# A change to a kernel

A Trainium2 kernel in Tile. Each change is traced through the code before it is run; then its result is given, and at the end why.

## The kernel

This version passes the check below. Parts that the changes do not touch are left out, as marked.

~~~python
from contextlib import ExitStack
import concourse.bass as bass
import concourse.tile as tile
from concourse import mybir
from concourse.masks import make_identity
from concourse._compat import with_exitstack
F32 = mybir.dt.float32
F32R = mybir.dt.float32r
BF16 = mybir.dt.bfloat16
I32 = mybir.dt.int32
AF = mybir.ActivationFunctionType
OP = mybir.AluOpType
AX = mybir.AxisListType
ENG = mybir.EngineType
PSUM = bass.MemoryType.PSUM
DRAM = bass.MemoryType.DRAM
P = 128
T = 4
Q = 19
STEP = 25
BIG = 4096
CAP = 64
EPS = 1e-5
LOWEST = -3.4028234663852886e38
def bcast_rows(ap, n):
    return bass.AP(tensor=ap.tensor, offset=ap.offset, ap=[[0, P], [1, n]])
@with_exitstack
def tile_gps_layer(ctx: ExitStack, tc: tile.TileContext, a, out):
    nc = tc.nc
    x, src, dst = a["x"], a["src"], a["dst"]
    N, D = x.shape
    E = src.shape[0]
    F = a["W0_0"].shape[1]
    NE, _, FE = a["W1e"].shape
    DC, FC, EC = D // P, F // P, FE // P
    H = 8
    DK = D // H
    NB = -(-(N + 1) // P)
    NGRP = -(-NB // T)
    J = NB + 1
    W = D + 1
    GW = (0, W)
    def rows_of(b):
        return min(P, N - b * P)
    def blocks(g):
        return range(g * T, min(NB, g * T + T))
    def load_rows(tiles, bs, queue):
        whole = [b for b in bs if rows_of(b) == P]
        if whole:
            queue.dma_start(
                tiles[:, :len(whole)],
                x[whole[0] * P:(whole[-1] + 1) * P, :].rearrange("(t p) d -> p t d", p=P))
        for i, b in enumerate(bs):
            if (r := rows_of(b)) < P:
                nc.vector.memset(tiles[:, i], 0.0)
                if r > 0:
                    queue.dma_start(tiles[:r, i], x[b * P:b * P + r, :])
    const = ctx.enter_context(tc.tile_pool(name="const", bufs=1))
    dram = ctx.enter_context(tc.tile_pool(name="dram", bufs=1, space=DRAM))
    xnT_d = dram.tile([P, DC, NB * P], F32, name="xnT_d")
    btab = dram.tile([NB * P, D], F32, name="btab")
    rdeg_d = dram.tile([NB * P], F32, name="rdeg_d")
    adjd = dram.tile([NGRP, P, NB, T * P], BF16, name="adjd")
    b1row = dram.tile([NE * FE], F32, name="b1row")
    tab = dram.tile([NB * P, W], F32, name="tab")
    corr = dram.tile([(NB + 1) * P, W], F32, name="corr")
    ident = const.tile([P, P], F32, name="ident")
    make_identity(nc, ident)
    ones = const.tile([P, P], F32, name="ones")
    nc.vector.memset(ones, 1.0)
    onesb = const.tile([P, P], BF16, name="onesb")
    nc.vector.memset(onesb, 1.0)
    eps = const.tile([P, 1], F32, name="eps")
    nc.vector.memset(eps, EPS)
    jmp = const.tile([P, P], I32, name="jmp")
    nc.gpsimd.iota(jmp, pattern=[[1, P]], base=0, channel_multiplier=-1)
    after = const.tile([P, P], BF16, name="after")
    nc.vector.tensor_scalar(after, jmp, 0.0, None, op0=OP.is_gt)
    before = const.tile([P, P], F32, name="before")
    nc.vector.tensor_scalar(before, jmp, 0.0, None, op0=OP.is_lt)
    spool_ctx = tc.tile_pool(name="sent", bufs=1, side="right")
    spool = spool_ctx.__enter__()
    sent = spool.tile([P, NB, 2, D], F32R, name="sent")
    ppool_ctx = tc.tile_pool(name="place", bufs=1, side="right")
    ppool = ppool_ctx.__enter__()
    iota_i = ppool.tile([P, P], I32, name="iota_i")
    nc.gpsimd.iota(iota_i, pattern=[[1, P]], base=0, channel_multiplier=0)
    iota1 = ppool.tile([P, P], BF16, name="iota1")
    nc.vector.tensor_scalar(iota1, iota_i, 1.0, None, op0=OP.add)
    place = ppool.tile([P, NB, J, 2], BF16, name="place")
    iota2 = ppool.tile([P, P, 2], BF16, name="iota2")
    nc.vector.tensor_copy(iota2, iota1[:, :, None].to_broadcast([P, P, 2]))
    deg = const.tile([P, NB], F32, name="deg")
    rdeg = const.tile([P, NB], F32, name="rdeg")
    misfit = const.tile([1, 1], I32, name="misfit")
    wmix = const.tile([P, DC, D], F32, name="wmix")
    bsumb = const.tile([P, D], F32, name="bsumb")
    with ExitStack() as p1:
        w1 = p1.enter_context(tc.tile_pool(name="wmix", bufs=1))
        pr = p1.enter_context(tc.tile_pool(name="pr", bufs=3, space=PSUM))
        pl_ = p1.enter_context(tc.tile_pool(name="pl", bufs=2, space=PSUM))
        pt1 = p1.enter_context(tc.tile_pool(name="pt1", bufs=2, space=PSUM))
        pgm = p1.enter_context(tc.tile_pool(name="pgm", bufs=1, space=PSUM))
        NP = -(-NB // 2)
        full = max(d for d in range(1, P + 1) if E % d == 0)
        PER = E // full
        CS = PER // STEP
        with ExitStack() as samples:
            sp = samples.enter_context(tc.tile_pool(name="samples", bufs=1))
            dsts = sp.tile([P, PER], I32, name="dsts")
            nc.sync.dma_start(dsts[:full], dst.rearrange("(p k) -> p k", k=PER))
            smf = sp.tile([P, CS], F32, name="smf")
            nc.vector.tensor_copy(smf[:full], dsts[:full].rearrange("p (c s) -> p c s", s=STEP)[:, :, 0])
            edge_i = sp.tile([P, NB], I32, name="edge_i")
            nc.gpsimd.iota(edge_i, pattern=[[P, NB]], base=0, channel_multiplier=0)
            edge = sp.tile([P, NB], F32, name="edge")
            nc.vector.tensor_copy(edge, edge_i)
            less = sp.tile([P, NB, CS], F32, name="less")
            nc.vector.tensor_tensor(less[:full], smf[:full, None, :].to_broadcast([full, NB, CS]),
                                    edge[:full, :, None].to_broadcast([full, NB, CS]), op=OP.is_lt)
            cnt = sp.tile([P, NB], F32, name="cnt")
            nc.vector.tensor_reduce(cnt[:full], less[:full], AX.X, OP.add)
            pb = pt1.tile([P, 512], F32, name="tp")
            nc.tensor.matmul(pb[:1, :NB], ones[:full, :1], cnt[:full], start=True, stop=True)
            begin_f = sp.tile([1, NB], F32, name="begin_f")
            nc.vector.tensor_scalar(begin_f, pb[:1, :NB], -1.0, float(STEP), op0=OP.add, op1=OP.mult)
            begin = w1.tile([1, NB], I32, name="begin")
            nc.vector.tensor_scalar(begin, begin_f, 0.0, float(E - Q * P), op0=OP.max, op1=OP.min)
            row_i = sp.tile([P, NP, Q, 2], I32, name="row_i")
            nc.gpsimd.iota(row_i, pattern=[[2, NP], [0, Q], [1, 2]], base=0, channel_multiplier=0)
            row = w1.tile([P, NP, Q, 2], BF16, name="row")
            nc.vector.tensor_copy(row, row_i)
            bsum = bsumb[:1]
            rowb = sp.tile([1, 3, D], F32, name="rowb")
# ... lines 135 to 137 left out
        wk = p1.enter_context(tc.tile_pool(name="work1", bufs=2))
        sm = p1.enter_context(tc.tile_pool(name="small", bufs=2))
        jdx_i = w1.tile([P, J, 2], I32, name="jdx_i")
        nc.gpsimd.iota(jdx_i, pattern=[[1, J], [0, 2]], base=64, channel_multiplier=0)
        jdx = w1.tile([P, J, 2], BF16, name="jdx")
        nc.vector.tensor_copy(jdx, jdx_i)
        mark = w1.tile([P, P], BF16, name="mark")
        nc.vector.tensor_scalar(mark, jmp, 0.0, float(BIG), op0=OP.is_equal, op1=OP.mult)
        nc.vector.tensor_add(mark, mark, after)
        wkv = w1.tile([P, DC, 2 * D], F32, name="wkv")
        nc.scalar.dma_start(wkv, a["WkvT"].rearrange("(c p) f -> p c f", p=P))
        bkv = w1.tile([1, 2 * D], F32, name="bkv")
        nc.scalar.dma_start(bkv, a["bkv"].rearrange("(o f) -> o f", o=1))
        wq = w1.tile([P, DC, D], F32, name="wq")
        nc.scalar.dma_start(wq, a["Wq"].rearrange("(c p) f -> p c f", p=P))
        wfc = w1.tile([P, DC, D], F32, name="wfc")
        nc.scalar.dma_start(wfc, a["WfcT"].rearrange("(c p) f -> p c f", p=P))
        bq = w1.tile([P, DC], F32, name="bq")
        nc.scalar.dma_start(bq, a["bq"])
        XB = 2
        xns = [w1.tile([P, T, W], F32, name=f"xn{k}") for k in range(XB)]
        for xn in xns:
            nc.vector.memset(xn[:, :, D:], 1.0)
        fits = w1.tile([P, NP, Q, 2], BF16, name="fits")
        gram = pgm.tile([P, 512], F32, name="gram")
        nc.vector.memset(fits[:1], 0.0)
        zeros = fits[:1].rearrange("p a q r -> p (a q r)")
        nc.tensor.matmul(gram[:, :2 * W - P], zeros[:, :P], zeros[:, :2 * W - P], start=True, stop=False)
        eds = w1.tile([P, NP, 2, 2, Q], I32, name="eds")
        if NB % 2:
            nc.vector.memset(eds[:, NP - 1, :, 1], 0)
        p1.enter_context(tc.manual_schedule(engines={ENG.PE, ENG.DVE, ENG.Activation, ENG.SP}))
        def load_nodes(g):
            load_rows(xns[g % XB][:, :, :D], blocks(g), nc.sync)
        def nodes(g):
# ... lines 173 to 175 left out
            st = wk.tile([P, T, nc.vector.BN_STATS_DIM], F32, name="st")
            mv = wk.tile([P, T, nc.vector.BN_AGGR_DIM], F32, name="mv")
# ... lines 178 to 183 left out
            sd = wk.tile([P, T], F32, name="sd")
            rs = wk.tile([P, T], F32, name="rs")
            off = wk.tile([P, T], F32, name="off")
# ... lines 187 to 200 left out
            xnT = wk.tile([P, DC, T * P], F32, name="xnT", bufs=1)
            for c in range(DC):
                tp = pt1.tile([P, T * P], F32, name="tp")
# ... lines 204 to 221 left out
        def load_edges(n):
            for _, w in zip(range(n), windows):
                at = nc.sync.value_load(begin[0:1, w:w + 1], min_val=0, max_val=E - Q * P)
                for k, e in enumerate((dst, src)):
                    nc.sync.dma_start(eds[:, w // 2, k, w % 2],
                                      e[bass.ds(at, Q * P)].rearrange("(p q) -> p q", q=Q))
        PB, PK = 2, 4
        NBAT = -(-NP // PB)
        facts, hots, ranks = {}, {}, {}
        def pairs(b, size):
            return slice(b * size, min(NP, b * size + size))
        def edges(k):
# ... lines 234 to 236 left out
            tmp = sm.tile([P, PK, 2, 2, Q], I32, name="tmp", bufs=1)
            blk = sm.tile([P, PK, 2, Q, 2], BF16, name="blk", bufs=1)
            loc = sm.tile([P, PK, 2, Q, 2], BF16, name="loc", bufs=1)
# ... lines 240 to 246 left out
            def flat(t):
                return t.rearrange("p a q r -> p a (q r)")
            def tile_(name, dt=BF16, **kw):
                return flat(sm.tile([P, PK, Q, 2], dt, name=name, **kw)[:, :n])
# ... lines 251 to 268 left out
            key = sm.tile([P, PK, Q, 2], BF16, name="key")
# ... lines 270 to 272 left out
            pay = sm.tile([P, PK, 2, Q, 2], BF16, name="pay")
# ... lines 274 to 281 left out
        def of_batch(b):
            k, i = divmod(b, PK // PB)
            n = min(PB, NP - b * PB)
            key, pay, *rest = facts[k]
            s = slice(i * PB, i * PB + n)
            return n, key[:, s], pay[:, s], *(t[:, s] for t in rest)
        QS = [(q, min(Q, q + 4)) for q in range(0, Q, 4)]
        def rank_of(b, m):
            hot, sofar = hots[b]
            i, (q0, q1) = m // len(QS), QS[m % len(QS)]
            pp = pr.tile([P, 4, J * 2], F32, name="rk")
# ... lines 293 to 303 left out
        def count(b):
            n, key, *_ = of_batch(b)
            hot = wk.tile([P, PB, Q, J, 2], BF16, name="hot")
# ... lines 307 to 312 left out
            sofar = wk.tile([P, PB, Q // 2, J * 2], BF16, name="sofar")
# ... lines 314 to 322 left out
        def assign(b):
            n, key, pay, mask, own, base = of_batch(b)
            hot, _ = hots[b]
            rank = sm.tile([P, PB, Q, 2], F32, name="rank")
# ... lines 327 to 332 left out
            def flat(t):
                return t.rearrange("p a q r -> p a (q r)")
            rk = flat(rank[:, :n])
            room = sm.tile([P, PB, Q, 2], F32, name="room")
# ... lines 337 to 344 left out
            slot = sm.tile([P, PB, Q, 2], BF16, name="slot")
            nc.vector.tensor_mul(flat(slot[:, :n]), rk, flat(fit))
            yield
            for i in range(n):
                routes = []
                for q0, q1 in QS:
                    nq = q1 - q0
                    route = wk.tile([P, 4, P, 2], BF16, name="route", bufs=7)
# ... lines 353 to 358 left out
                for q0, q1 in ((0, 8), (8, Q)):
                    carry = wk.tile([P, Q - 8, 2, J, 2], BF16, name="carry", bufs=3)
# ... lines 361 to 367 left out
                pl = pl_.tile([P, 2, 2, J], F32, name="rt")
# ... lines 369 to 386 left out
        def mixing():
# ... lines 388 to 390 left out
            gs, m1 = (x0[:, :DC * n].rearrange("p (c d) -> p c d", c=DC) for n in (W, D))
            vk = x0[:, DC * W:DC * W + D].rearrange("p (c k) -> p c k", c=DC)
            gk, plain = x1[:, :DC * D].rearrange("p (c d) -> p c d", c=DC), x1[:1, DC * D:DC * D + 2 * D]
            nc.scalar.copy(gs[:, 0], gram[:, :W])
            nc.scalar.copy(gs[:, 1, P:], gram[:, GW[1]:GW[1] + W - P])
            yield
            tp = pt1.tile([P, 512], F32, name="tp")
# ... lines 398 to 401 left out
            tp = pt1.tile([P, 512], F32, name="tp")
            nc.tensor.transpose(tp[:NE * EC, :P], b1p, ident)
            b1t = x0[:NE * EC, DC * W + D:DC * W + D + P]
            nc.scalar.copy(b1t, tp[:NE * EC, :P])
            nc.scalar.dma_start(b1row.rearrange("(k p) -> k p", p=P), b1t)
            yield
            for i in range(DC):
                pm = pt1.tile([P, 512], F32, name="tp")
# ... lines 410 to 414 left out
            pm = pt1.tile([P, 512], F32, name="tp")
# ... lines 416 to 427 left out
            for c in range(DC):
                cs = slice(c * P, (c + 1) * P)
                vs = slice(D + c * P, D + (c + 1) * P)
                pm = pt1.tile([P, 512], F32, name="tp")
# ... lines 432 to 441 left out
            for c in range(DC):
                pm = pt1.tile([P, 512], F32, name="tp")
# ... lines 444 to 447 left out
            for i in range(DC):
                pm = pt1.tile([P, 512], F32, name="tp")
# ... lines 450 to 454 left out
            pm = pt1.tile([P, 512], F32, name="tp")
# ... lines 456 to 462 left out
            pm = pt1.tile([P, 512], F32, name="tp")
            nc.tensor.matmul(pm[:, :D], ones[:1, :], bsum, start=True, stop=True)
            nc.scalar.copy(bsumb, pm[:, :D])
        def chained(*parts):
            for part in parts:
                yield from part
        EARLY = 2
# ... lines 470 to 502 left out
        kept = w1.tile([P, 1], F32, name="kept")
        nc.vector.tensor_reduce(kept, fits.rearrange("p a q r -> p (a q r)"), AX.X, OP.add)
        pm = pt1.tile([P, 512], F32, name="tp")
        nc.tensor.matmul(pm[:1, :1], ones[:, :1], kept, start=True, stop=True)
        nc.vector.tensor_scalar(misfit, pm[:1, :1], float(E), None, op0=OP.not_equal)
    wpool_ctx = tc.tile_pool(name="wgnn", bufs=1)
    wpool = wpool_ctx.__enter__()
    weights = {}
    for name in ("W0_0", "W1_0", "W0_1", "W1_1"):
        k, f = a[name].shape
        weights[name] = wpool.tile([P, k // P, f], F32, name="w" + name)
        nc.gpsimd.dma_start(weights[name], a[name].rearrange("(c p) f -> p c f", p=P))
    bh2 = wpool.tile([P, 2, FC], F32, name="bh2")
    nc.gpsimd.dma_start(bh2, a["bh"])
    bh = wpool.tile([P, FC], F32, name="bh")
    nc.gpsimd.tensor_add(bh, bh2[:, 0], bh2[:, 1])
    apool_ctx = tc.tile_pool(name="agg", bufs=1)
    apool = apool_ctx.__enter__()
    aggT = apool.tile([P, DC, NB * P], F32, name="aggT")
    degp = apool.tile([P, NB, NGRP], F32, name="degp")
    def products(pg, sums, adj, g, j):
        n = len(blocks(g))
        if j == 0:
            sums[g] = [pg.tile([P, T * P], F32, name=f"sum{c}") for c in range(DC)]
        for c in range(DC):
            for k in range(2):
                nc.tensor.matmul(sums[g][c][:, :n * P], sent[:, j, k, c * P:(c + 1) * P],
                                 adj[:, :n * P], start=(j == 0 and k == 0),
                                 stop=(j == NB - 1 and k == 1))
    steps = [(g, j) for g in range(NGRP) for j in range(NB)]
    def aggregate():
        with ExitStack() as s:
            hp = s.enter_context(tc.tile_pool(name="hots", bufs=4))
            ap = s.enter_context(tc.tile_pool(name="adj", bufs=4))
            pa = s.enter_context(tc.tile_pool(name="pa", bufs=4, space=PSUM))
            pg = s.enter_context(tc.tile_pool(name="pg", bufs=2, space=PSUM))
            s.enter_context(tc.manual_schedule(engines={ENG.PE, ENG.DVE, ENG.Activation}))
            hots, adjs, sums = {}, {}, {}
            def one_hots(t):
                g, j = steps[t]
                bs = blocks(g)
                n = len(bs)
                def compared(m, v0):
                    oh = hp.tile([P, m, P, 2], BF16, name=f"oh{m}")
                    nc.vector.tensor_tensor(
                        oh, iota2[:, None].to_broadcast([P, m, P, 2]),
                        place[:, j, v0:v0 + m, None, :].to_broadcast([P, m, P, 2]), op=OP.is_equal)
                    return oh
                hots[t] = (compared(n, bs[0]), compared(1, NB) if j in bs else None)
            def adjacency(t):
                g, j = steps[t]
                n = len(blocks(g))
                pt = pa.tile([P, T * P], F32, name="pt")
# ... lines 556 to 565 left out
                adj = ap.tile([P, T * P], F32R, name="adj")
# ... lines 567 to 569 left out
            def keep(t):
                g, j = steps[t]
                n = len(blocks(g))
                kept = ap.tile([P, T * P], BF16, name="kept")
                nc.vector.tensor_copy(kept[:, :n * P], adjs[t][:, :n * P].bitcast(F32))
                nc.sync.dma_start(adjd[g, :, j, :n * P], kept[:, :n * P])
            AH, AB = 3, 2
# ... lines 577 to 590 left out
    def aggregate_any(first_conv):
        CE = E // P
        with tc.If(nc.values_load(misfit[0:1, 0:1], min_val=0, max_val=1) == 1), ExitStack() as s:
            wk = s.enter_context(tc.tile_pool(name="any", bufs=1))
            pp = s.enter_context(tc.tile_pool(name="pany", bufs=1, space=PSUM))
            zero = wk.tile([P, W], F32, name="zero")
# ... lines 597 to 599 left out
            for b in range(NB):
                v = wk.tile([P, W], F32, name="v")
# ... lines 602 to 608 left out
            spare = wk.tile([P, 1], F32, name="spare")
            sp_i = wk.tile([P, 1], I32, name="sp_i")
            nc.gpsimd.iota(sp_i, pattern=[[0, 1]], base=NB * P, channel_multiplier=1)
            nc.vector.tensor_copy(spare, sp_i)
            def column(load):
                for k in range(2):
                    ix = wk.tile([P, 2], I32, name="ix")
                    load(ix, k)
                    rowsv = wk.tile([P, W], F32, name="rowsv")
# ... lines 618 to 620 left out
                    to = wk.tile([P, 1], F32, name="to")
                    nc.vector.tensor_copy(to, ix[:, 0:1])
                    dg = wk.tile([P, P], F32, name="dg")
                    nc.vector.tensor_scalar(dg, ident, to, None, op0=OP.mult)
                    pt = pp.tile([P, P], F32, name="pt")
                    nc.tensor.matmul(pt, ones, dg, start=True, stop=True)
                    same = wk.tile([P, P], F32, name="same")
                    nc.vector.tensor_scalar(same, pt, to, None, op0=OP.is_equal)
                    pm = pp.tile([P, W], F32, name="pm")
                    nc.tensor.matmul(pm, same, rowsv, start=True, stop=True)
                    earlier = wk.tile([P, P], F32, name="earlier")
                    nc.vector.tensor_mul(earlier, same, before)
                    seen = wk.tile([P, 1], F32, name="seen")
                    nc.vector.tensor_reduce(seen, earlier, AX.X, OP.max)
                    at = wk.tile([P, 1], F32, name="at")
# ... lines 636 to 638 left out
                    at_i = wk.tile([P, 1], I32, name="at_i")
                    nc.vector.tensor_copy(at_i, at)
                    cur = wk.tile([P, W], F32, name="cur")
# ... lines 642 to 648 left out
            def full_column(c):
                def load(ix, k):
                    for m, e in enumerate((dst, src) if k == 0 else (src, dst)):
                        nc.sync.dma_start(ix[:, m:m + 1],
                                          e[bass.ds(c * P, P)].rearrange("(p o) -> p o", o=1))
                return load
# ... lines 655 to 657 left out
                def load(ix, k):
                    nc.vector.memset(ix, N)
                    for m, e in enumerate((dst, src) if k == 0 else (src, dst)):
                        nc.sync.dma_start(ix[:E % P, m:m + 1],
                                          e[CE * P:].rearrange("(p o) -> p o", o=1))
                column(load)
            for b in range(NB):
                v = wk.tile([P, W], F32, name="v2")
                nc.sync.dma_start(v, corr[b * P:(b + 1) * P, :])
                if first_conv:
                    for c in range(DC):
                        pt = pp.tile([P, P], F32, name="pt")
# ... lines 670 to 672 left out
                else:
                    base = wk.tile([P, D], F32, name="base")
# ... lines 675 to 684 left out
    JL = 7
    lp_ctx = tc.tile_pool(name="reload", bufs=2, side="right")
    lp = lp_ctx.__enter__()
    with ExitStack() as p2:
        wk = p2.enter_context(tc.tile_pool(name="work2", bufs=2))
        ph = p2.enter_context(tc.tile_pool(name="ph", bufs=4, space=PSUM))
        py = p2.enter_context(tc.tile_pool(name="py", bufs=2, space=PSUM))
        p2.enter_context(tc.manual_schedule(engines={ENG.PE, ENG.DVE, ENG.Activation}))
        w = weights
        loads = {}
        def load_group(g):
            bs = blocks(g)
            cols = slice(bs[0] * P, (bs[-1] + 1) * P)
            xnT = wk.tile([P, DC, T * P], F32, name="xnT2")
            nc.sync.dma_start(xnT[:, :, :len(bs) * P], xnT_d[:, :, cols])
            loads[g] = xnT
# ... lines 701 to 703 left out
        pd = py.tile([P, 512], F32, name="pz")
        nc.tensor.transpose(pd[:NB, :P], rdeg, ident)
        rdT = wk.tile([P, T * P], F32, name="hT0", bufs=1)[:NB, :P]
        nc.vector.tensor_copy(rdT, pd[:NB, :P])
        nc.sync.dma_start(rdeg_d.rearrange("(b p) -> b p", p=P), rdT)
        for g in range(NGRP):
# ... lines 710 to 713 left out
            rd = wk.tile([P, T * P], F32, name="rd", bufs=1)
            nc.sync.dma_start(rd[:, :n * P], bcast_rows(rdeg_d[cols], n * P))
            bt = wk.tile([P, T, D], F32, name="bt", bufs=1)
# ... lines 717 to 719 left out
            pm = [ph.tile([P, 512], F32, name="mm") for _ in range(FC)]
# ... lines 721 to 728 left out
            hT = [wk.tile([P, T * P], F32, name=f"hT{f}", bufs=1) for f in range(FC)]
# ... lines 730 to 734 left out
            for i, b in enumerate(bs):
                ts = slice(i * P, (i + 1) * P)
                pb = py.tile([P, 512], F32, name="pb")
# ... lines 738 to 744 left out
                pz = py.tile([P, 512], F32, name="pz")
# ... lines 746 to 751 left out
    apool_ctx.__exit__(None, None, None)
    wpool_ctx.__exit__(None, None, None)
    aggregate_any(False)
    SPAN = NB * P + P
    TILES = (2 * N) // P + NE
    BLANK = NE * SPAN
    NOWHERE = 2 ** 13
    WT, WAIT, SUM, SD, MEAN, R = range(D, D + 6)
    lists = dram.tile([BLANK + P, R], F32, name="lists")
    waiting = dram.tile([NB * P, D], F32, name="waiting")
    sync = mybir.DependencyInfo(mybir.DependencyClass.Sync, mybir.DependencyReason.DATA)
    gc = ctx.enter_context(tc.tile_pool(name="gate", bufs=1))
    wg = gc.tile([P, DC, NE], F32, name="wg")
    nc.sync.dma_start(wg, a["Wg"].rearrange("(c p) e -> p c e", p=P))
    bg2 = gc.tile([P, 2, NE], F32, name="bg2")
    nc.sync.dma_start(bg2, bcast_rows(a["bgate"], 2 * NE).rearrange("p (k e) -> p k e", e=NE))
    bg = gc.tile([P, NE], F32, name="bg")
    nc.vector.tensor_add(bg, bg2[:, 0], bg2[:, 1])
    first = gc.tile([P, T, NE], F32, name="first")
    for e in range(NE):
        nc.vector.memset(first[:, :, e], float(NE - e))
    lowest = gc.tile([P, T, NE], F32, name="lowest")
    nc.vector.memset(lowest, LOWEST)
    home_i = gc.tile([P, NE], I32, name="home_i")
    nc.gpsimd.iota(home_i, pattern=[[SPAN, NE]], base=0, channel_multiplier=0)
    home = gc.tile([P, NE], F32, name="home")
    nc.vector.tensor_copy(home, home_i)
    tok_i = gc.tile([P, NB], I32, name="tok_i")
    nc.gpsimd.iota(tok_i, pattern=[[P, NB]], base=0, channel_multiplier=1)
    tok = gc.tile([P, NB], F32, name="tok")
    nc.vector.tensor_copy(tok, tok_i)
    blank = gc.tile([P, R], F32, name="blank")
    nc.vector.memset(blank, 0.0)
    zeroed = []
    for b in range(NB):
        zeroed.append(nc.sync.dma_start(waiting[b * P:(b + 1) * P, :], blank[:, :D]))
    nc.vector.memset(blank[:, WAIT:SUM + 1], float(NOWHERE))
    nc.sync.dma_start(lists[BLANK:, :], blank)
    ahead = gc.tile([P, NB + 1, NE], BF16, name="ahead")
    nc.vector.memset(ahead[:, 0], 0.0)
    plan = gc.tile([1, 2, P], I32, name="plan")
    ends = gc.tile([1, NE], I32, name="ends")
    we1 = ctx.enter_context(tc.tile_pool(name="wexp1", bufs=1))
    w1e = we1.tile([P, NE, DC, FE], F32, name="w1e")
    listed = []
    with ExitStack() as p3:
        wk = p3.enter_context(tc.tile_pool(name="work3", bufs=2))
        ap = p3.enter_context(tc.tile_pool(name="adj2", bufs=5))
        pg = p3.enter_context(tc.tile_pool(name="pg2", bufs=2, space=PSUM))
        ps = p3.enter_context(tc.tile_pool(name="ps3", bufs=2, space=PSUM))
        py = p3.enter_context(tc.tile_pool(name="py3", bufs=2, space=PSUM))
        p3.enter_context(tc.manual_schedule(engines={ENG.PE, ENG.DVE, ENG.Activation}))
        adjs, sums, loaded = {}, {}, {}
        def reload(t):
            g, j = steps[t]
            n = len(blocks(g))
            many = lp.tile([P, JL, T * P], BF16, name="many")
            nc.sync.dma_start(many[:, :, :n * P], adjd[g, :, j:j + JL, :n * P])
            loaded[g, j] = many
        def widen(t):
            g, j = steps[t]
            n = len(blocks(g))
            adj = ap.tile([P, T * P], F32R, name="adj2")
            from_ = loaded[g, j - j % JL][:, j % JL, :n * P]
            if t % 2:
                nc.scalar.copy(adj[:, :n * P], from_)
            else:
                nc.vector.tensor_copy(adj[:, :n * P], from_)
            adjs[t] = adj
        def gate(g):
            bs = blocks(g)
            n = len(bs)
            bt = wk.tile([P, T, D], F32, name="bt3")
            nc.sync.dma_start(
                bt[:, :n], btab[bs[0] * P:(bs[-1] + 1) * P, :].rearrange("(t p) d -> p t d", p=P))
            agT = wk.tile([P, DC, T * P], F32, name="agT")
            nc.vector.tensor_copy(agT[:, 0, :n * P], sums[g][0][:, :n * P])
            nc.scalar.copy(agT[:, 1, :n * P], sums[g][1][:, :n * P])
            yield
            yield
            st = wk.tile([P, T, nc.vector.BN_STATS_DIM], F32, name="st3")
            mv = wk.tile([P, T, nc.vector.BN_AGGR_DIM], F32, name="mv3")
            sd = wk.tile([P, T], F32, name="sd3")
            rs = wk.tile([P, T], F32, name="rs3")
            for i, b in enumerate(bs):
                pt = py.tile([P, 512], F32, name="py")
# ... lines 838 to 849 left out
            rows = wk.tile([P, T, 2, R], F32, name="rows")
# ... lines 851 to 858 left out
            yT = wk.tile([P, DC, T * P], F32, name="yT", bufs=1)
            for c in range(DC):
                tp = ps.tile([P, T * P], F32, name="tp")
# ... lines 862 to 867 left out
            lg = wk.tile([P, T, NE], F32, name="lg")
            pl = py.tile([P, 512], F32, name="py")
# ... lines 870 to 876 left out
            top = wk.tile([P, 2, T], F32, name="top")
            rank = wk.tile([P, 2, T], F32, name="rank")
            pick = wk.tile([P, 2, T, NE], F32, name="pick")
            l2 = wk.tile([P, T, NE], F32, name="l2")
# ... lines 881 to 896 left out
            gw = wk.tile([P, 2, T], F32, name="gw")
            ex = wk.tile([P, T], F32, name="ex")
            nc.vector.tensor_sub(ex[:, :n], top[:, 1, :n], top[:, 0, :n])
            nc.scalar.activation(ex[:, :n], ex[:, :n], AF.Exp)
            both = wk.tile([P, T, NE], BF16, name="both")
# ... lines 902 to 910 left out
            pr = py.tile([P, 512], F32, name="py")
# ... lines 912 to 922 left out
            at = wk.tile([P, T, NE], F32, name="at")
            nc.vector.tensor_tensor(at[:, :n], pr[:, :n * NE].rearrange("p (t e) -> p t e", e=NE),
                                    home[:, None, :].to_broadcast([P, n, NE]), op=OP.add)
            place_f = wk.tile([P, 2, T], F32, name="place_f")
            place_i = wk.tile([P, 2, T], I32, name="place_i")
# ... lines 928 to 933 left out
            late = wk.tile([P, 2, T], F32, name="late")
# ... lines 935 to 938 left out
            for k in range(2):
                for col, m in ((SUM, k), (WAIT, 1 - k)):
                    nc.vector.scalar_tensor_tensor(rows[:, :n, k, col], late[:, m, :n],
                                                   float(NOWHERE), tok[:, bs[0]:bs[-1] + 1],
                                                   op0=OP.mult, op1=OP.add)
# ... lines 944 to 956 left out
            if g < NE:
                nc.gpsimd.dma_start(w1e[:, g], a["W1e"][g].rearrange("(c p) f -> p c f", p=P))
        AH = 4
        running = iter(())
        for t in range(len(steps) + AH):
            if t < len(steps):
                if steps[t][1] % JL == 0:
                    reload(t)
                widen(t)
            next(running, None)
# ... lines 967 to 975 left out
        pn = py.tile([P, 512], F32, name="py")
# ... lines 977 to 985 left out
        til_i = wk.tile([P, NE], I32, name="til_i")
        nc.vector.tensor_scalar(til_i, pn[:, :NE], float(P - 1), None, op0=OP.add)
        nc.vector.tensor_scalar(til_i, til_i, 7, None, op0=OP.logical_shift_right)
        per = wk.tile([P, 2, NE], F32, name="per")
        nc.vector.memset(per[:, 0], 1.0)
        nc.vector.tensor_copy(per[:, 1], til_i)
        upto = wk.tile([P, NE], F32, name="upto")
        nc.vector.tensor_tensor_scan(upto, per[:, 1], ones[:, :NE], 0.0, op0=OP.add, op1=OP.mult)
        past = wk.tile([P, NE], F32, name="past")
        nc.vector.tensor_scalar(past, upto, tok[:, 0:1], None, op0=OP.is_le)
        nc.vector.tensor_mul(per, per, past[:, None, :].to_broadcast([P, 2, NE]))
        of = wk.tile([P, 2], F32, name="of")
        nc.vector.tensor_reduce(of, per, AX.X, OP.add)
        spec = wk.tile([P, 2], F32, name="spec")
# ... lines 1000 to 1005 left out
        diag = wk.tile([P, 2, P], F32, name="diag")
        nc.vector.tensor_tensor(diag, ident[:, None, :].to_broadcast([P, 2, P]),
                                spec[:, :, None].to_broadcast([P, 2, P]), op=OP.mult)
        pd = py.tile([P, 512], F32, name="py")
# ... lines 1010 to 1014 left out
    we = ctx.enter_context(tc.tile_pool(name="wexp", bufs=1, side="right"))
    w2e = we.tile([P, NE, EC, D], F32, name="w2e")
    for e in range(NE):
        queue = nc.sync if e % 2 else nc.scalar
        queue.dma_start(w2e[:, e], a["W2e"][e].rearrange("(c p) d -> p c d", p=P))
    b1c = we.tile([P, NE, FE], F32, name="b1c")
    nc.scalar.dma_start(b1c.rearrange("p e f -> p (e f)"), bcast_rows(b1row, NE * FE))
    b2c = we.tile([P, NE, D], F32, name="b2c")
    nc.sync.dma_start(b2c.rearrange("p e d -> p (e d)"), bcast_rows(a["b2e"], NE * D))
    with ExitStack() as p4:
        wk = p4.enter_context(tc.tile_pool(name="work4", bufs=4))
        pt4 = p4.enter_context(tc.tile_pool(name="pt4", bufs=2, space=PSUM))
        ph4 = p4.enter_context(tc.tile_pool(name="ph4", bufs=2, space=PSUM))
        po4 = p4.enter_context(tc.tile_pool(name="po4", bufs=2, space=PSUM))
        p4.enter_context(tc.manual_schedule(
            engines={ENG.PE, ENG.DVE, ENG.Activation, ENG.SP, ENG.Pool}))
        tiles, pre, hid, yTs, whose, outs = {}, {}, {}, {}, {}, {}
        stores = {}
        gots = [wk.tile([P, D], F32, name=f"got{k}", bufs=1) for k in range(4)]
        for got in gots:
            nc.vector.memset(got, 0.0)
        def load(t):
            at = nc.sync.value_load(plan[0:1, 1, t:t + 1], min_val=0, max_val=BLANK)
            row = wk.tile([P, R], F32, name="row", bufs=9)
            ld = nc.sync.dma_start(row, lists[bass.ds(at, P), :])
            for st in listed:
                tc.add_manual_dep(ld.ins, st.ins.name, sync, reason="lists are complete")
            tiles[t] = row
        def turn(t):
            row = tiles[t]
            tp = pt4.tile([P, DC, P], F32, name="tp4")
            for c in range(DC):
                nc.tensor.transpose(tp[:, c], row[:, c * P:(c + 1) * P], ident)
            yT = wk.tile([P, DC, P], F32, name="yT4")
            nc.scalar.copy(yT, tp)
            yTs[t] = yT
        def up(t):
            yT = yTs.pop(t)
            e, e2 = (q.value_load(plan[0:1, 0, t:t + 1], min_val=0, max_val=NE - 1)
                     for q in (nc.tensor, nc.vector))
            whose[t] = e, e2
            pm = ph4.tile([P, FE], F32, name="pm4")
            for c in range(DC):
                nc.tensor.matmul(pm, yT[:, c], w1e[:, bass.ds(e, 1), c, :].rearrange("p o f -> p (o f)"),
                                 start=(c == 0), stop=(c == DC - 1))
            hb = wk.tile([P, FE], F32, name="hb")
            nc.vector.tensor_add(hb, pm, b1c[:, bass.ds(e2, 1), :].rearrange("p o f -> p (o f)"))
            pre[t] = hb
        def hidden(t):
            hb = pre.pop(t)
            tp = ph4.tile([P, EC, P], F32, name="th4")
            for f in range(EC):
                nc.tensor.transpose(tp[:, f], hb[:, f * P:(f + 1) * P], ident)
            hT = wk.tile([P, EC, P], F32, name="hT4")
            nc.scalar.activation(hT, tp, AF.Relu)
            hid[t] = hT
        def down(t):
            hT, row = hid.pop(t), tiles[t]
            e, e2 = whose.pop(t)
            po = po4.tile([P, D], F32, name="po4")
# ... lines 1075 to 1077 left out
            res = wk.tile([P, D], F32, name="res", bufs=5)
            nc.vector.tensor_add(res, po, b2c[:, bass.ds(e2, 1), :].rearrange("p o d -> p (o d)"))
            at = wk.tile([P, 2], I32, name="at", bufs=5)
            nc.vector.tensor_copy(at, row[:, WAIT:SUM + 1])
            nc.scalar.mul(res, res, row[:, WT:WT + 1])
            outs[t] = res, at
            first_ = wk.tile([P, D], F32, name="first")
            nc.vector.scalar_tensor_tensor(first_, row[:, :D], row[:, SD:SD + 1], res, op0=OP.mult,
                                           op1=OP.add)
            nc.vector.tensor_scalar(first_, first_, row[:, MEAN:MEAN + 1], None, op0=OP.add)
            st = nc.gpsimd.indirect_dma_start(
                out=waiting, out_offset=bass.IndirectOffsetOnAxis(ap=at[:, 0:1], axis=0),
                in_=first_, in_offset=None, bounds_check=N - 1, oob_is_err=False)
            tc.declare_no_dep(st.ins, group="waiting", reason="every row is written once")
            tc.add_to_no_dep_group("waiting", st.ins)
            for zero in zeroed:
                tc.add_manual_dep(st.ins, zero.ins.name, sync, reason="zeros are written before")
            stores[t] = st
        def gather(t):
            ga = nc.gpsimd.indirect_dma_start(
                out=gots[t % 4], out_offset=None, in_=waiting,
                in_offset=bass.IndirectOffsetOnAxis(ap=outs[t][1][:, 1:2], axis=0),
                bounds_check=N - 1, oob_is_err=False)
            tc.declare_no_dep(ga.ins, group="waiting", reason="only rows of lists before")
            tc.add_to_no_dep_group("waiting", ga.ins)
            for before_ in [stores[t - 1]] if t else zeroed:
                tc.add_manual_dep(ga.ins, before_.ins.name, sync, reason="lists before")
        def total(t):
            res, at = outs.pop(t)
            tiles.pop(t)
            both = wk.tile([P, D], F32, name="both")
            nc.vector.tensor_add(both, res, gots[t % 4])
            st = nc.gpsimd.indirect_dma_start(
                out=out, out_offset=bass.IndirectOffsetOnAxis(ap=at[:, 1:2], axis=0),
                in_=both, in_offset=None, bounds_check=N - 1, oob_is_err=False)
            tc.declare_no_dep(st.ins, group="out", reason="every row is written once")
            tc.add_to_no_dep_group("out", st.ins)
# ... lines 1115 to 1133 left out
def kernel(**inputs):
# ... lines 1135 to 1138 left out
    def by_partition(b):
        return b.reshape(*b.shape[:-1], -1, P)
# ... lines 1141 to 1157 left out
    a = {k[3:-5]: nc.dram_tensor(k, x.shape, mybir.dt.from_np(x.dtype), kind="ExternalInput").ap()
         for k, x in arrays.items()}
    out = nc.dram_tensor("out_0_dram", v["x"].shape, F32, kind="ExternalOutput").ap()
# ... lines 1161 to 1165 left out
~~~

## The check

Each version is built for the chip and then run in the instruction-level simulator with its race detector on. The run must end, and the outputs must be finite and agree with the reference within bounds. A version can fail by a data race, a semaphore race, a deadlock, NaN or inf, wrong values, a read of memory that it has not written, or a refusal by the build. The simulator fills memory that was never written with NaN and refuses most reads of bytes that still belong to an earlier tile. Tile gives a tile its slot at its first write; tiles of one tag take their slots in the order in which the code first writes them, while other ready work may be reordered; a deadlock over slots is found when the kernel is built.

## Change 1, to the kernel above

~~~diff
--- before.py
+++ after.py
@@ -38,6 +38,10 @@
     NB = -(-(N + 1) // P)
     NGRP = -(-NB // T)
     J = NB + 1
+    SPAN = NB * P + P
+    TILES = (2 * N) // P + NE
+    BLANK = NE * SPAN
+    NOWHERE, NONE = 2 ** 13, 2 ** 16
     W = D + 1
     GW = (0, W)
     def rows_of(b):
@@ -62,6 +66,7 @@
     rdeg_d = dram.tile([NB * P], F32, name="rdeg_d")
     adjd = dram.tile([NGRP, P, NB, T * P], BF16, name="adjd")
     b1row = dram.tile([NE * FE], F32, name="b1row")
+    ybuf = dram.tile([TILES * P, D], F32, name="ybuf")
     tab = dram.tile([NB * P, W], F32, name="tab")
     corr = dram.tile([(NB + 1) * P, W], F32, name="corr")
     ident = const.tile([P, P], F32, name="ident")
@@ -388,6 +393,10 @@
             x0, x1 = (xns[k].rearrange("p t w -> p (t w)") for k in range(2))
             b1p = x1[:, :NE * EC]
             nc.scalar.dma_start(b1p, a["b1e"].rearrange("p e c -> p (e c)"))
+            none = x0[:, DC * W + D:DC * W + 2 * D]
+            nc.vector.memset(none, 0.0)
+            nc.sync.dma_start(ybuf.rearrange("(t p) d -> p t d", p=P),
+                                            none[:, None, :].to_broadcast([P, TILES, D]))
             gs, m1 = (x0[:, :DC * n].rearrange("p (c d) -> p c d", c=DC) for n in (W, D))
             vk = x0[:, DC * W:DC * W + D].rearrange("p (c k) -> p c k", c=DC)
             gk, plain = x1[:, :DC * D].rearrange("p (c d) -> p c d", c=DC), x1[:1, DC * D:DC * D + 2 * D]
@@ -401,7 +410,7 @@
             yield
             tp = pt1.tile([P, 512], F32, name="tp")
             nc.tensor.transpose(tp[:NE * EC, :P], b1p, ident)
-            b1t = x0[:NE * EC, DC * W + D:DC * W + D + P]
+            b1t = x1[:NE * EC, DC * D:DC * D + P]
             nc.scalar.copy(b1t, tp[:NE * EC, :P])
             nc.scalar.dma_start(b1row.rearrange("(k p) -> k p", p=P), b1t)
             yield
@@ -685,11 +694,18 @@
     JL = 7
     lp_ctx = tc.tile_pool(name="reload", bufs=2, side="right")
     lp = lp_ctx.__enter__()
+    loaded = {}
+    def reload(t):
+        g, j = steps[t]
+        n = len(blocks(g))
+        many = lp.tile([P, JL, T * P], BF16, name="many")
+        nc.sync.dma_start(many[:, :, :n * P], adjd[g, :, j:j + JL, :n * P])
+        loaded[g, j] = many
     with ExitStack() as p2:
         wk = p2.enter_context(tc.tile_pool(name="work2", bufs=2))
         ph = p2.enter_context(tc.tile_pool(name="ph", bufs=4, space=PSUM))
         py = p2.enter_context(tc.tile_pool(name="py", bufs=2, space=PSUM))
-        p2.enter_context(tc.manual_schedule(engines={ENG.PE, ENG.DVE, ENG.Activation}))
+        p2.enter_context(tc.manual_schedule(engines={ENG.PE, ENG.DVE, ENG.Activation, ENG.SP}))
         w = weights
         loads = {}
         def load_group(g):
@@ -749,16 +765,14 @@
                 nc.scalar.copy(sent[:, b, 0], pz[:, :D])
                 nc.vector.tensor_sub(sent[:, b, 1], pz[:, :D], sent[:, b, 0].bitcast(F32))
             nc.sync.dma_start(btab[cols, :].rearrange("(t p) d -> p t d", p=P), bt[:, :n])
+            if g == 1:
+                for t in range(0, 2 * JL, JL):
+                    reload(t)
     apool_ctx.__exit__(None, None, None)
     wpool_ctx.__exit__(None, None, None)
     aggregate_any(False)
-    SPAN = NB * P + P
-    TILES = (2 * N) // P + NE
-    BLANK = NE * SPAN
-    NOWHERE = 2 ** 13
-    WT, WAIT, SUM, SD, MEAN, R = range(D, D + 6)
+    WT, OTHER, SUM, SD, MEAN, R = range(D, D + 6)
     lists = dram.tile([BLANK + P, R], F32, name="lists")
-    waiting = dram.tile([NB * P, D], F32, name="waiting")
     sync = mybir.DependencyInfo(mybir.DependencyClass.Sync, mybir.DependencyReason.DATA)
     gc = ctx.enter_context(tc.tile_pool(name="gate", bufs=1))
     wg = gc.tile([P, DC, NE], F32, name="wg")
@@ -782,17 +796,17 @@
     nc.vector.tensor_copy(tok, tok_i)
     blank = gc.tile([P, R], F32, name="blank")
     nc.vector.memset(blank, 0.0)
-    zeroed = []
-    for b in range(NB):
-        zeroed.append(nc.sync.dma_start(waiting[b * P:(b + 1) * P, :], blank[:, :D]))
-    nc.vector.memset(blank[:, WAIT:SUM + 1], float(NOWHERE))
+    nc.vector.memset(blank[:, OTHER:OTHER + 1], float(NONE))
+    nc.vector.memset(blank[:, SUM:SUM + 1], float(NOWHERE))
     nc.sync.dma_start(lists[BLANK:, :], blank)
     ahead = gc.tile([P, NB + 1, NE], BF16, name="ahead")
     nc.vector.memset(ahead[:, 0], 0.0)
     plan = gc.tile([1, 2, P], I32, name="plan")
     ends = gc.tile([1, NE], I32, name="ends")
+    shift = gc.tile([P, NE], F32, name="shift")
     we1 = ctx.enter_context(tc.tile_pool(name="wexp1", bufs=1))
     w1e = we1.tile([P, NE, DC, FE], F32, name="w1e")
+    b1c = we1.tile([P, NE, FE], F32, name="b1c")
     listed = []
     with ExitStack() as p3:
         wk = p3.enter_context(tc.tile_pool(name="work3", bufs=2))
@@ -801,13 +815,7 @@
         ps = p3.enter_context(tc.tile_pool(name="ps3", bufs=2, space=PSUM))
         py = p3.enter_context(tc.tile_pool(name="py3", bufs=2, space=PSUM))
         p3.enter_context(tc.manual_schedule(engines={ENG.PE, ENG.DVE, ENG.Activation}))
-        adjs, sums, loaded = {}, {}, {}
-        def reload(t):
-            g, j = steps[t]
-            n = len(blocks(g))
-            many = lp.tile([P, JL, T * P], BF16, name="many")
-            nc.sync.dma_start(many[:, :, :n * P], adjd[g, :, j:j + JL, :n * P])
-            loaded[g, j] = many
+        adjs, sums = {}, {}
         def widen(t):
             g, j = steps[t]
             n = len(blocks(g))
@@ -824,7 +832,7 @@
             bt = wk.tile([P, T, D], F32, name="bt3")
             nc.sync.dma_start(
                 bt[:, :n], btab[bs[0] * P:(bs[-1] + 1) * P, :].rearrange("(t p) d -> p t d", p=P))
-            agT = wk.tile([P, DC, T * P], F32, name="agT")
+            agT = wk.tile([P, DC, T * P], F32, name="agT", bufs=1)
             nc.vector.tensor_copy(agT[:, 0, :n * P], sums[g][0][:, :n * P])
             nc.scalar.copy(agT[:, 1, :n * P], sums[g][1][:, :n * P])
             yield
@@ -847,7 +855,7 @@
             nc.scalar.activation(sd[:, :n], mv[:, :n, 1], AF.Sqrt, bias=eps)
             yield
             nc.vector.reciprocal(rs[:, :n], sd[:, :n])
-            rows = wk.tile([P, T, 2, R], F32, name="rows")
+            rows = wk.tile([P, T, 2, R], F32, name="rows", bufs=1)
             for i in range(n):
                 nc.vector.tensor_scalar(rows[:, i, 0, :D], bt[:, i], mv[:, i, 0:1], rs[:, i:i + 1],
                                         op0=OP.subtract, op1=OP.mult)
@@ -937,10 +945,10 @@
                                         op=OP.is_lt)
             yield
             for k in range(2):
-                for col, m in ((SUM, k), (WAIT, 1 - k)):
-                    nc.vector.scalar_tensor_tensor(rows[:, :n, k, col], late[:, m, :n],
-                                                   float(NOWHERE), tok[:, bs[0]:bs[-1] + 1],
-                                                   op0=OP.mult, op1=OP.add)
+                nc.vector.scalar_tensor_tensor(rows[:, :n, k, SUM], late[:, k, :n], float(NOWHERE),
+                                               tok[:, bs[0]:bs[-1] + 1], op0=OP.mult, op1=OP.add)
+                nc.vector.scalar_tensor_tensor(rows[:, :n, k, OTHER], late[:, k, :n], float(NONE),
+                                               place_f[:, 1 - k, :n], op0=OP.mult, op1=OP.add)
                 yield
             for i, b in enumerate(bs):
                 r = rows_of(b)
@@ -956,11 +964,13 @@
                     listed.append(st_)
             if g < NE:
                 nc.gpsimd.dma_start(w1e[:, g], a["W1e"][g].rearrange("(c p) f -> p c f", p=P))
+            elif g == NE:
+                nc.gpsimd.dma_start(b1c.rearrange("p e f -> p (e f)"), bcast_rows(b1row, NE * FE))
         AH = 4
         running = iter(())
         for t in range(len(steps) + AH):
             if t < len(steps):
-                if steps[t][1] % JL == 0:
+                if steps[t][1] % JL == 0 and steps[t] not in loaded:
                     reload(t)
                 widen(t)
             next(running, None)
@@ -991,6 +1001,9 @@
         nc.vector.tensor_copy(per[:, 1], til_i)
         upto = wk.tile([P, NE], F32, name="upto")
         nc.vector.tensor_tensor_scan(upto, per[:, 1], ones[:, :NE], 0.0, op0=OP.add, op1=OP.mult)
+        nc.vector.memset(shift[:, 0:1], 0.0)
+        nc.vector.tensor_scalar(shift[:, 1:], per[:, 1, :NE - 1], float(P), -float(SPAN), op0=OP.mult,
+                                op1=OP.add)
         past = wk.tile([P, NE], F32, name="past")
         nc.vector.tensor_scalar(past, upto, tok[:, 0:1], None, op0=OP.is_le)
         nc.vector.tensor_mul(per, per, past[:, None, :].to_broadcast([P, 2, NE]))
@@ -1003,7 +1016,7 @@
         nc.vector.scalar_tensor_tensor(spec[:, 1:2], spec[:, 1:2], float(P), of[:, 0:1],
                                        op0=OP.mult, op1=OP.add)
         nc.vector.tensor_scalar(spec[:, 1:2], spec[:, 1:2], float(BLANK), None, op0=OP.min)
-        diag = wk.tile([P, 2, P], F32, name="diag")
+        diag = wk.tile([P, 2, P], F32, name="diag", bufs=1)
         nc.vector.tensor_tensor(diag, ident[:, None, :].to_broadcast([P, 2, P]),
                                 spec[:, :, None].to_broadcast([P, 2, P]), op=OP.mult)
         pd = py.tile([P, 512], F32, name="py")
@@ -1017,8 +1030,6 @@
     for e in range(NE):
         queue = nc.sync if e % 2 else nc.scalar
         queue.dma_start(w2e[:, e], a["W2e"][e].rearrange("(c p) d -> p c d", p=P))
-    b1c = we.tile([P, NE, FE], F32, name="b1c")
-    nc.scalar.dma_start(b1c.rearrange("p e f -> p (e f)"), bcast_rows(b1row, NE * FE))
     b2c = we.tile([P, NE, D], F32, name="b2c")
     nc.sync.dma_start(b2c.rearrange("p e d -> p (e d)"), bcast_rows(a["b2e"], NE * D))
     with ExitStack() as p4:
@@ -1029,7 +1040,6 @@
         p4.enter_context(tc.manual_schedule(
             engines={ENG.PE, ENG.DVE, ENG.Activation, ENG.SP, ENG.Pool}))
         tiles, pre, hid, yTs, whose, outs = {}, {}, {}, {}, {}, {}
-        stores = {}
         gots = [wk.tile([P, D], F32, name=f"got{k}", bufs=1) for k in range(4)]
         for got in gots:
             nc.vector.memset(got, 0.0)
@@ -1077,36 +1087,33 @@
                                  start=(f == 0), stop=(f == EC - 1))
             res = wk.tile([P, D], F32, name="res", bufs=5)
             nc.vector.tensor_add(res, po, b2c[:, bass.ds(e2, 1), :].rearrange("p o d -> p (o d)"))
-            at = wk.tile([P, 2], I32, name="at", bufs=5)
-            nc.vector.tensor_copy(at, row[:, WAIT:SUM + 1])
             nc.scalar.mul(res, res, row[:, WT:WT + 1])
+            st = nc.sync.dma_start(ybuf[t * P:(t + 1) * P, :], res)
+            if t >= 2:
+                tc.declare_no_dep(st.ins, group="gathers", reason="they read rows of lists before")
+            over = wk.tile([P, NE], F32, name="over")
+            nc.vector.tensor_scalar(over, home, row[:, OTHER:OTHER + 1], None, op0=OP.is_le)
+            nc.vector.tensor_mul(over, over, shift)
+            by = wk.tile([P, 2], F32, name="by")
+            nc.vector.tensor_reduce(by[:, 0:1], over, AX.X, OP.add)
+            nc.vector.memset(by[:, 1:], 0.0)
+            at = wk.tile([P, 2], I32, name="at", bufs=6)
+            nc.vector.tensor_add(at, row[:, OTHER:SUM + 1], by)
             outs[t] = res, at
-            first_ = wk.tile([P, D], F32, name="first")
-            nc.vector.scalar_tensor_tensor(first_, row[:, :D], row[:, SD:SD + 1], res, op0=OP.mult,
-                                           op1=OP.add)
-            nc.vector.tensor_scalar(first_, first_, row[:, MEAN:MEAN + 1], None, op0=OP.add)
-            st = nc.gpsimd.indirect_dma_start(
-                out=waiting, out_offset=bass.IndirectOffsetOnAxis(ap=at[:, 0:1], axis=0),
-                in_=first_, in_offset=None, bounds_check=N - 1, oob_is_err=False)
-            tc.declare_no_dep(st.ins, group="waiting", reason="every row is written once")
-            tc.add_to_no_dep_group("waiting", st.ins)
-            for zero in zeroed:
-                tc.add_manual_dep(st.ins, zero.ins.name, sync, reason="zeros are written before")
-            stores[t] = st
         def gather(t):
             ga = nc.gpsimd.indirect_dma_start(
-                out=gots[t % 4], out_offset=None, in_=waiting,
-                in_offset=bass.IndirectOffsetOnAxis(ap=outs[t][1][:, 1:2], axis=0),
-                bounds_check=N - 1, oob_is_err=False)
-            tc.declare_no_dep(ga.ins, group="waiting", reason="only rows of lists before")
-            tc.add_to_no_dep_group("waiting", ga.ins)
-            for before_ in [stores[t - 1]] if t else zeroed:
-                tc.add_manual_dep(ga.ins, before_.ins.name, sync, reason="lists before")
+                out=gots[t % 4], out_offset=None, in_=ybuf,
+                in_offset=bass.IndirectOffsetOnAxis(ap=outs[t][1][:, 0:1], axis=0),
+                bounds_check=TILES * P - 1, oob_is_err=False)
+            tc.add_to_no_dep_group("gathers", ga.ins)
         def total(t):
             res, at = outs.pop(t)
-            tiles.pop(t)
+            row = tiles.pop(t)
             both = wk.tile([P, D], F32, name="both")
-            nc.vector.tensor_add(both, res, gots[t % 4])
+            nc.vector.scalar_tensor_tensor(both, row[:, :D], row[:, SD:SD + 1], gots[t % 4],
+                                           op0=OP.mult, op1=OP.add)
+            nc.vector.scalar_tensor_tensor(both, res, row[:, MEAN:MEAN + 1], both, op0=OP.add,
+                                           op1=OP.add)
             st = nc.gpsimd.indirect_dma_start(
                 out=out, out_offset=bass.IndirectOffsetOnAxis(ap=at[:, 1:2], axis=0),
                 in_=both, in_offset=None, bounds_check=N - 1, oob_is_err=False)
~~~

### Trace

1. The diff, in order.
 - SPAN, TILES, BLANK and NOWHERE move to the top; NONE = 65536 is new.
 - DRAM tile `ybuf` [TILES*P, D] is new.
 - `mixing` zeroes x0 columns 770..1025 and broadcasts them into `ybuf` on SP; `b1t` moves from x0 to x1 at column 512.
 - `reload` and `loaded` move before p2. SP joins p2's manual order. Two reloads are issued at g == 1.
 - `waiting` and `zeroed` go; column WAIT becomes OTHER. `shift` [P, NE] is added to gc, and `b1c` moves to we1.
 - `agT`, `rows` and `diag` drop to one buffer.
 - OTHER gets the partner's place; `b1c` loads at g == NE; `shift` is computed from `per`.
 - `down` stores `res` to `ybuf` and computes `at`; `gather` reads `ybuf`; `total` adds the residual.

2. Constants. `NE`, `NB` and `N` are assigned before the moved lines, and `ybuf` is created after TILES. `R` is still D+6, with WT, OTHER, SUM, SD, MEAN at D..D+4, so `row[:, OTHER:SUM + 1]` is two adjacent columns. The names resolve.

3. Zero fill. D = 256, since `agT[:, 0]` and `agT[:, 1]` go with DC = 2. x0 has T*W = 1028 columns. `gs` takes 0..513, `vk` 514..769, `none` 770..1025: disjoint and in range. The memset covers 128 partitions. The DMA source is [P, TILES, D] with a zero step in the middle, the destination `(t p) d -> p t d`, the same shape. The Trainium skill lets a DMA source repeat elements and asks only that each destination element be named once, which holds here. Every row of `ybuf` is therefore written.

4. Does `b1t` in x1 collide? It covers columns 512.. of NE*EC partitions; `plain` covers x1[:1, 512:1024]; `b1p` ends at NE*EC, at most 128, below 512. `gk` ends at 512. The only overlap is `plain` on partition 0. No printed line writes `plain` before `b1t`; its uses lie in left-out lines of `mixing`. If they follow the `b1row` store, Tile tracks the write after read. Nothing printed shows a value lost.

5. p2 on SP. Would program order block? `rdeg_d` is stored from `rdT`, then each group loads `rd`, `bt`, and stores `btab`. `bt` has one buffer: its load for g+1 follows the `btab` store of g in code, so its release precedes it. The printed part of `load_group` uses two slots; its call sites are left out. At g == 1 the loop gives t = 0 and 7: two `many` tiles for two slots, both first uses, so neither waits for a release. `adjd` was stored in the aggregation, tracked as a DRAM tile. No printed cycle arises.

6. p3 reloads. At t = 0 and 7 the key is in `loaded`, so no second load happens. At t = 14 `reload` needs the first slot; `widen(0..6)` is earlier in code, so it is freed. `widen` looks up `loaded[g, j - j % JL]`, the same keys.

7. Single buffers in p3. `agT` for g+1 is written at the start of the next gate, and `rows` later in it. With gates run one after another from `running`, the previous accesses precede. The code that replaces `running` is partly left out. `diag` is made once, so one buffer serves.

8. Is `b1c` loaded? `elif g == NE` needs NGRP > NE. The passing code already loads `w1e[:, g]` only for g < NE, hence NGRP >= NE; equality would leave `b1c` unwritten. The sizes are not printed. `reload` takes whole blocks of seven, so NB divides by 7: NB = 21, 28, 35 give NGRP = 6, 7, 9. With NE = 4, or any NE below those, the branch runs at a real g. This remains open only on an unprinted number.

9. Space in p3. `b1c` adds NE*FE*4 bytes. Savings: `agT` 4096, `rows` 4*2*262*4 = 8384, `diag` 1024, together 13504. With NE = 4 and FE = 512 the growth is 8192, so the pool total shrinks. FE is at most 512 by the `pm4` bank. p4 loses `first` (4 KiB) and gains small `over` and `by`. The full total cannot be formed.

10. Index arithmetic. `late[k] = 1` marks the entry whose SUM goes out of bounds, so it is the earlier one; `late[k] = 0` gives OTHER = partner's place, in an earlier list. Take place = 2*SPAN + r. `over` is 1 for e = 0, 1, 2; `shift` sums to 0 + (n0*P - SPAN) + (n1*P - SPAN), giving (n0 + n1)*P + r. That is exactly the partner's row in `ybuf`, because tiles are laid out list after list. `shift` reads `per[:, 1]` before the multiplication by `past`, and DVE is in manual order. For NONE, 65536 minus at most (NE-1)*SPAN stays above TILES*P-1, so the row is skipped. Its SUM is out of bounds too, so stale `gots` bytes are never stored to `out`. `blank` rows carry both marks.

11. Values. `res` is scaled by WT before the `ybuf` store, as Tile orders ScalarE's write against the DMA. `total` gives row*SD + gots, then (res + MEAN) + that: the old sum regrouped. fp32 inputs to an int32 `at` are small exact integers. `scalar_tensor_tensor` writes `both` over its second tensor at equal addresses. All operands are in SBUF and start at partition 0.

12. Are gather and store ordered? Skill text says nothing orders DMAs across queues except completion semaphores. `gather(t)` is only added to the group and declares no exemption, so it keeps its read-after-write dependency on every earlier store of `ybuf`. `stores` and the manual dependencies went with the removed scatter. The exemption falls on store t >= 2 against earlier gathers: gather(s), s < t, reads rows of tiles below s, by step 10 in a different and earlier list. Store t writes rows t*P..t*P+127. The bytes are disjoint, so no overlapping access remains.

13. Lifetimes. `row` is now read in `total`, held longer within nine slots; `at` has six. A load leading `total` by nine tiles would wait for a slot. The stage offsets sit in left-out lines. `res` with five slots already bounds `total` within five tiles of `down`, leaving about four for load through `down`; nothing printed exceeds that.

14. Weighing. Remaining doubts are the `row` slots, g == NE, and whether the detector accepts the exempted store. None becomes a failure on the printed lines. The riskiest access is the gather from `ybuf` beside later stores, closed by `gather` keeping its dependencies and by `place_f[:, 1 - k, :n]` pointing into an earlier list. A pass is expected.

Verdict before the run: it passes the check (chance of passing: 74 in 100).

### Result

The version passed the check.

## Why change 1 passed

A near version failed with a data race:

~~~text
RaceCondition: Single-core race (core 0)
READ(ybuf_65) without proper synchronization with prior op WRITE(ybuf_65) that updates DMAHW2_49 to 2960, but this READ only waited on DMAHW2_49 >= 2944. Both are SDMA packets (numbered per (queue, engine) ring, over the whole run, in the order their producers registered them): prior is packets on HWDGE queue of SP (qSPDynamicHW) engines 0,1,2,3,4,5,6,7,8,9,10,11,12,13,14,15 (#1037 on engine 0); current is packet #227 on SWDGE queue 0 (qPoolDynamic) engine 4: different DMA queues, and nothing but a waited semaphore orders packets across queues. Remedy: wait the earlier DMA's semaphore before i [cut]
[cut]
~~~

From that version to this one:

~~~diff
--- before.py
+++ after.py
@@ -396,6 +396,6 @@
             none = x0[:, DC * W + D:DC * W + 2 * D]
             nc.vector.memset(none, 0.0)
-            zeroed.append(nc.sync.dma_start(ybuf.rearrange("(t p) d -> p t d", p=P),
-                                            none[:, None, :].to_broadcast([P, TILES, D])))
+            nc.sync.dma_start(ybuf.rearrange("(t p) d -> p t d", p=P),
+                                            none[:, None, :].to_broadcast([P, TILES, D]))
             gs, m1 = (x0[:, :DC * n].rearrange("p (c d) -> p c d", c=DC) for n in (W, D))
             vk = x0[:, DC * W:DC * W + D].rearrange("p (c k) -> p c k", c=DC)
@@ -473,5 +473,4 @@
             nc.tensor.matmul(pm[:, :D], ones[:1, :], bsum, start=True, stop=True)
             nc.scalar.copy(bsumb, pm[:, :D])
-        zeroed = []
         def chained(*parts):
             for part in parts:
@@ -1042,5 +1041,4 @@
             engines={ENG.PE, ENG.DVE, ENG.Activation, ENG.SP, ENG.Pool}))
         tiles, pre, hid, yTs, whose, outs = {}, {}, {}, {}, {}, {}
-        stores = {}
         gots = [wk.tile([P, D], F32, name=f"got{k}", bufs=1) for k in range(4)]
         for got in gots:
@@ -1094,7 +1092,4 @@
             if t >= 2:
                 tc.declare_no_dep(st.ins, group="gathers", reason="they read rows of lists before")
-            tc.add_to_no_dep_group("stores", st.ins)
-            tc.add_manual_dep(st.ins, zeroed[0].ins.name, sync, reason="zeros are written before")
-            stores[t] = st
             over = wk.tile([P, NE], F32, name="over")
             nc.vector.tensor_scalar(over, home, row[:, OTHER:OTHER + 1], None, op0=OP.is_le)
@@ -1111,8 +1106,5 @@
                 in_offset=bass.IndirectOffsetOnAxis(ap=outs[t][1][:, 0:1], axis=0),
                 bounds_check=TILES * P - 1, oob_is_err=False)
-            tc.declare_no_dep(ga.ins, group="stores", reason="only rows of lists before")
             tc.add_to_no_dep_group("gathers", ga.ins)
-            tc.add_manual_dep(ga.ins, (stores[t - 1] if t else zeroed[0]).ins.name, sync,
-                              reason="lists before")
         def total(t):
             res, at = outs.pop(t)
~~~

The easiest place to break is the move of the partner sum from DRAM `waiting` to `ybuf`. Stores now leave on `nc.sync` and gathers on `nc.gpsimd`, so two different queues touch the same rows. `gather` carries only `tc.add_to_no_dep_group("gathers", ga.ins)` and declares no exemption for itself. It therefore keeps Tile's tracked dependency on the earlier `ybuf` writes.

The near version added `tc.declare_no_dep(ga.ins, group="stores", ...)`, put every store in that group, and gave back one edge, to `stores[t - 1]` (or `zeroed[0]` for t = 0). Its READ of `ybuf` waited for DMAHW2 >= 2944 where the WRITE brings 2960: one 16-step short. The message does not name the pair. The rule is the message's, that only a waited semaphore orders packets across queues, and the Trainium skill's DMA page agrees: HWDGE completion is not FIFO per issuing engine, and the ordering it gives a kernel author is a wait on the earlier DMA's own completion semaphore.

The reverse exemption, on stores with `t >= 2`, remains. `place_f[:, 1 - k, :n]` with `shift` is meant to point each real gather at an earlier list's rows, which a later store does not write.

The trace in hindsight. The forecast was right. Step 12 decided it: the gather keeps its dependencies while only later stores are exempt.

Step 2 is false: "`R` is still D+6". `range(D, D + 6)` has six values ending at D+5, so R = D+5 = 261. Step 9 inherits this: "4*2*262*4 = 8384" should be 4*2*261*4 = 8352, and "together 13504" should be 13472. The growth also omits `shift`, NE*4 bytes; for the assumed NE = 4 and FE = 512 the total still shrinks.

Steps 4, 5, 7, 10 and 13 rest partly on left-out lines. In step 10 the meaning of `late` is inferred; in step 8 NE and NB are guesses. The pass settles the doubts over `row` slots, the `b1c` load and the exempted store in this run, not on a chip.

When a scatter on one DMA queue becomes a store on another, check that the gather still waits for every store whose rows it may read.
